# A change to a kernel

A Trainium2 kernel in raw Bass. Each change is traced through the code before it is run; then its result is given, and at the end why.

## The inputs

From the reference program:

~~~python
kernel_name = 'mk_early_fusion_embed_d1_tok_img768_r4_804004'
~~~

The reference program's inputs, by name, type and shape:

~~~text
x: float32 [64, 3, 64, 64]
x_txt: int32 [64, 77]
mask_BS_i1_0: int32 [64, 77]
pos_BS: int32 [64, 77]
mask_BS_i0_1: int32 [64, 77]
itok_BS_0_3: int32 [64, 77]
itok_BS_0_9: int32 [64, 77]
L0_tok_W: float32 [192, 768]
L0_tok_b: float32 [192]
L0_txt_W_word: float32 [30522, 192]
L0_txt_W_type: float32 [2, 192]
L0_txt_W_pos: float32 [128, 192]
L0_txt_W_match_ent: float32 [2, 192]
L0_txt_W_sf_ent: float32 [4, 192]
L0_txt_W_match_tok: float32 [2, 192]
L0_txt_W_sf_tok: float32 [4, 192]
L0_txt_W_etype: float32 [10, 192]
L0_txt_W_atype_ent: float32 [2, 192]
L0_txt_W_amatch: float32 [4, 192]
L0_txt_ln_gamma: float32 [192]
L0_txt_ln_beta: float32 [192]
L0_attn_w_qkv: float32 [192, 768]
L0_attn_temp: float32 [12, 1]
L0_attn_w_out: float32 [768, 192]
L0_attn_b_out: float32 [192]
L0_ffn_P: float32 [8, 192, 16]
L0_ffn_C: float32 [8, 64, 16]
L0_ffn_W1: float32 [8, 64, 16, 32]
L0_ffn_b1: float32 [8, 64, 32]
L0_ffn_W2: float32 [8, 64, 32, 16]
L0_ffn_b2: float32 [8, 64, 16]
L0_ffn_G1: float32 [128, 64]
L0_ffn_g1b: float32 [64]
L0_ffn_G2: float32 [64, 192]
L0_ffn_g2b: float32 [192]
~~~

## The kernel

This version passes the check below. Parts that the changes do not touch are left out, as marked.

~~~python
from contextlib import ExitStack
import numpy as np
import concourse.bass as bass
from concourse import mybir
from concourse.alu_op_type import AluOpType as ALU
ACT = mybir.ActivationFunctionType
AX = mybir.AxisListType
F32 = mybir.dt.float32
BF16 = mybir.dt.bfloat16
I32 = mybir.dt.int32
B = 64
NI, NT = 16, 77
N = NI + NT
TOK = B * N
D = 192
D1 = D - 128
KIN = 768
KC = KIN // 128
JJ = 11
TT = 112
SMALL = 26
HEADS, DH = 12, 64
INNER = HEADS * DH
CH = INNER // 128
UB = 4
UT = UB * N
ST = 124
SUB = UT // ST
UNITS = B // UB
S, R, M, H, G = 8, 16, 64, 32, 64
E = S * M
TN = 496
TILES = TOK // TN
TSUB = TN // ST
EB, KH = M // 16, H // 8
PAIRS = S // 2
BLOCKS = 2 * EB
QUADS = BLOCKS * PAIRS
ZP = [0, 0, 0, 1, 1, 2]
WP = [0, 1, 2, 0, 1, 0]
ZROWS = 6 * R + 3
SENTINEL = -3.0e38
LATE = 28200
ARENA = 38840
# ... lines 45 to 70 stand in the diff
    with ExitStack() as ctx:
        def sem(name):
            return ctx.enter_context(nc.semaphore(name))
        def sb(name, shape, dt=F32):
            return ctx.enter_context(nc.sbuf_tensor(name, shape, dt))
        h0 = nc.dram_tensor("h0_scratch", (TOK, D), F32, kind="Internal").ap()
        h1d = nc.dram_tensor("h1_scratch", (TOK, D), F32, kind="Internal").ap()
        zq = nc.dram_tensor("z_parts", (3, S * R, TOK), BF16, kind="Internal").ap()
        bq = nc.dram_tensor("bias_codes", (S * R, TOK), F32, kind="Internal").ap()
        gq = nc.dram_tensor("gates", (E, TOK), F32, kind="Internal").ap()
        ident = sb("ident", [128, 128])
        w1s = sb("w1_stack", [ZROWS, E * H], BF16)
        w2p = sb("w2_pad", [128, S * 16, 32])
        b2p = sb("b2_pad", [128, PAIRS, 32])
        g1w = sb("g1w", [128, G])
        g1b = sb("g1b", [G, 1])
        g2w = sb("g2w", [G + 1, D])
        arena = sb("arena", [128, ARENA])
        class Carver:
            def __init__(self, start=0, end=ARENA):
                self.at, self.end = start, end
            def __call__(self, rows, shape, dt=F32):
                words = int(np.prod(shape)) * (2 if dt == BF16 else 4)
                words = -(-words // 4)
                ap = arena[0:rows, self.at:self.at + words]
                self.at += words
                assert self.at <= self.end, self.at
                if dt != F32:
                    ap = ap.bitcast(dt)
                if len(shape) > 1:
                    names = "abcd"[:len(shape)]
# ... lines 102 to 112 stand in the diff
        w1f = cr(128, [2048])
        w1r = cr(128, [2048])
        b1r = cr(32, [512])
        w2f = cr(128, [EB, S, KH * R])
        wtok = c1(128, [KC, D])
        tokb = c1(1, [D])
        ones_row = c1(1, [128])
        wpos = c1(128, [D])
        wsmall = c1(SMALL, [D])
        rowidx = c1(SMALL, [1])
        iota_i = c1(128, [1], I32)
        iota_f = c1(128, [1])
        widx = c1(TT, [JJ * 4], I32)
        wnow = c1(TT, [2, 4], I32)
        pos_ids = c1(128, [B * NT], I32)
        small_ids = c1(SMALL, [B * NT], I32)
        word = c1(TT, [2, 4, D])
        ohp = c1(128, [2, 4, TT])
        ohs = c1(SMALL, [2, 4, TT])
        emb = c1(TT, [2, 4 * D])
        tst = c1(TT, [4, 6])
        tmv = c1(TT, [4, 2])
        tve = c1(TT, [4])
        trs = c1(TT, [4])
        tneg = c1(TT, [4])
        mhalf = c1(TT, [4])
        tnorm = c1(TT, [2, 4, D])
        tgam = c1(TT, [D])
# ... lines 141 to 144 left out
        b1f = c1(32, [EB, 128])
# ... lines 146 to 161 left out
        attended_end = c2.at
# ... lines 163 to 182 left out
        prc = c2(128, [1])
        pi = c2(128, [N + 1])
        pss = c2(128, [1])
        pse = c2(128, [1])
        rsc = c2(128, [CH, UB])
        dots = c2(128, [CH, UB])
        dsc = c2(128, [CH, UB])
        dmi = c2(128, [CH, UB])
        natt = c2(128, [CH, UB])
        h1 = c2(ST, [SUB, D])
        zf = c2(128, [UT])
        zr = c2(128, [UT])
        zh = c2(128, [3, UT], BF16)
        sc = c2(ST, [SUB, S, M + 8])
        v8 = c2(ST, [SUB, S, 8])
        v4 = c2(ST, [SUB, S, 8])
        mr = c2(ST, [SUB, S, M + 8])
        sd = c2(ST, [SUB, E])
        se = c2(ST, [SUB, E])
        gu = c2(ST, [SUB, E])
        gs = c2(ST, [SUB, S])
        gr = c2(ST, [SUB, S])
        gg = c2(ST, [SUB, E])
        ct = Carver(LATE, LATE + 3 * 1024 + 3 * 256)
        gh = ct(128, [4, UT])
        bt = ct(128, [UT])
        c3 = Carver()
        gst = c3(128, [2, PAIRS, TN])
# ... lines 211 to 217 stand in the diff
        y1 = c3(G + 1, [TN])
        bias_t = c3(128, [TN])
        h1t = c3(ST, [TSUB, D])
        outt = c3(ST, [2, TSUB, D])
        s_w = sem("weights_loaded")
        s_w1f, s_w2f, s_b2f = sem("w1_raw_loaded"), sem("w2_raw_loaded"), sem("b2_raw_loaded")
        s_const = sem("pool_constants")
        s_cstd = sem("dve_constants")
        s_zero = sem("constants_zeroed")
        s_wc, s_ws = sem("w1_cast_to_part"), sem("w1_rest_taken")
        s_bc = sem("b2_placed")
        s_w2c = sem("w2_placed")
        s_stack = sem("w1_stack_written")
        s_xt = sem("patches_loaded")
        s_tl = sem("text_tables_loaded")
        s_ix = sem("word_ids_loaded")
        s_tneg, s_xm = sem("means_negated"), sem("mean_taken_off")
        s_word = [sem("words_gathered0"), sem("words_gathered1")]
        s_oh, s_tps, s_emb, s_tst = sem("onehots_made"), sem("table_rows_summed"), sem("emb_summed"), sem("text_stats")
        s_tmv, s_tve, s_trs, s_tn = sem("text_moments"), sem("text_var_eps"), sem("text_rstd"), sem("text_normed")
        s_tmul, s_to = sem("text_scaled"), sem("text_ready")
        s_todma = [sem("text_stored0"), sem("text_stored1")]
        s_ips, s_iev = sem("image_summed"), sem("image_copied")
        s_idma = [sem("image_stored0"), sem("image_stored1")]
        s_w2l = sem("attention_weights_loaded")
        s_c2 = sem("attention_constants")
        s_c2d = sem("attention_constants_dve")
        s_x0, s_xr, s_xb = sem("x0_loaded"), sem("residual_loaded"), sem("residual_biased")
# ... lines 246 to 254 left out
        s_nm, s_inv, s_L = sem("norms_floored"), sem("norms_inverted"), sem("head_weights")
        s_lg, s_lt, s_lm, s_pe = sem("logits"), sem("logits_tempered"), sem("logits_max"), sem("logits_exp")
        s_pr, s_pi, s_ps, s_pse, s_pix = (sem("pi_recip"), sem("pi_made"), sem("pi_sum"), sem("pi_sum_eps"),
                                          sem("pi_complete"))
        s_pb = sem("pi_spread")
        s_wpi, s_rsc = sem("w_pi"), sem("pi_scale_copied")
        s_w2pi = sem("w2_pi")
        s_dt, s_ds, s_dm, s_na = sem("dots_summed"), sem("dots_scaled"), sem("dots_negated"), sem("neg_attn")
        s_o, s_hp, s_h1, s_h1d = sem("attended"), sem("out_product"), sem("h1_ready"), sem("h1_stored")
        s_z, s_zf, s_z1, s_zr, s_z2, s_z3, s_zd = (sem("z_product"), sem("z_copied"), sem("z_part1"), sem("z_rest"),
                                                   sem("z_part2"), sem("z_part3"), sem("z_stored"))
        s_sp, s_sc, s_v8, s_v4, s_mr = (sem("scores"), sem("scores_copied"), sem("top8"), sem("top4"),
                                        sem("chosen_marked"))
        s_sd, s_se, s_gu, s_gs, s_gr, s_gg = (sem("scores_shifted"), sem("scores_exp"), sem("gates_raw"),
                                              sem("gates_summed"), sem("gates_recip"), sem("gates_ready"))
        s_gt, s_gc, s_gd = sem("gates_transposed"), sem("gates_copied"), sem("gates_stored")
        s_gl = [sem(f"gates_loaded{q}") for q in range(2)]
        s_zl = [sem(f"codes_loaded{q}") for q in range(2)]
        s_ones = sem("one_rows_set")
        s_hp1, s_hid = sem("hidden_product"), sem("hidden_gelu")
        s_gat, s_pg = sem("hidden_gated"), sem("hidden_gated_by_pool")
        s_code, s_comb = sem("chunk_decoded"), sem("code_copied")
        s_f1, s_y1, s_f2, s_out = sem("g1_product"), sem("g1_gelu"), sem("g2_product"), sem("out_added")
        s_h1l, s_od = sem("h1_loaded"), [sem("out_stored0"), sem("out_stored1")]
        def wait_apart(eng, *waits):
            held = [(sm, v if isinstance(v, int) else eng.to_reg(v)) for sm, v in waits]
            if any(not isinstance(v, int) for _, v in held):
# ... lines 282 to 288 stand in the diff
            return (s * KH + k) * EB + hb
        h0_b = h0.rearrange("(b n) d -> b n d", b=B)
        h0_u = h0.rearrange("(u s p) d -> u p s d", s=SUB, p=ST)
        h1_u = h1d.rearrange("(u s p) d -> u p s d", s=SUB, p=ST)
        h1_t = h1d.rearrange("(u s p) d -> u p s d", s=TSUB, p=ST)
        out_t = t["out"].rearrange("b n d -> (b n) d").rearrange("(u s p) d -> u p s d", s=TSUB, p=ST)
        gq_w = gq.rearrange("(q e) t -> e q t", e=128)
        gq_r = gq.rearrange("(j o m) t -> o m j t", j=PAIRS, o=2)
        zq_r = zq.rearrange("p (j o r) t -> p o r j t", j=PAIRS, o=2)
        def units_first(ap, e):
            return ap.rearrange("p (e k m h) -> p e k h m", e=EB, k=KH, m=16)[:, e]
        def stacked(ap, e):
            return ap.rearrange("p (k h e m) -> p e k h m", e=EB, k=KH, m=16)[:, e]
        s_wnow = sem("word_indices_placed")
        s_bp, s_bt, s_bd, s_bl = (sem("bias_product"), sem("bias_copied"), sem("bias_stored"),
                                  sem("bias_loaded"))
        s_cb = sem("bias_added")
        def stage1_over(eng):
            eng.wait_ge(s_todma[0], 64 * 6)
            eng.wait_ge(s_todma[1], 64 * 5)
            eng.wait_ge(s_idma[0], 16 * 4)
            eng.wait_ge(s_idma[1], 16 * 4)
            eng.wait_ge(s_ws, 2)
            eng.wait_ge(s_bc, 1)
            eng.wait_ge(s_w2c, 1)
        def has(u):
            return not isinstance(u, int) or 0 <= u < UNITS
# ... lines 316 to 321 left out
        block = ctx.enter_context(nc.Block())
        @block.sync
        def _(sp):
# ... lines 325 to 327 left out
            sp.dma_start(pos_ids, t["pos_ids"][0:1, :].to_broadcast([128, B * NT])).then_inc(s_tl, 16)
            sp.dma_start(wpos, t["w_pos"]).then_inc(s_tl, 16)
            sp.dma_start(wsmall, t["w_small"]).then_inc(s_tl, 16)
            sp.dma_start(tgam, t["gamma"][0:1, :].to_broadcast([TT, D])).then_inc(s_tl, 16)
            sp.dma_start(tbet, t["beta"][0:1, :].to_broadcast([TT, D])).then_inc(s_tl, 16)
# ... lines 333 to 335 left out
            for s in range(S):
                sp.dma_start(b1f[KH * s:KH * s + KH],
                             t["b1"][16 * s:16 * s + 16].rearrange("(e k) x -> k e x", e=EB)).then_inc(s_w1f, 16)
            sp.dma_start(b2f, t["b2"]).then_inc(s_b2f, 16)
            sp.dma_start(g1w[:], t["g1"]).then_inc(s_w, 16)
            sp.dma_start(g1b[:], t["g1b"]).then_inc(s_w, 16)
            sp.dma_start(g2w[0:G], t["g2"]).then_inc(s_w, 16)
            sp.dma_start(g2w[G:G + 1], t["g2b"]).then_inc(s_w, 16)
# ... lines 344 to 346 left out
            sp.dma_start(bout, t["b_out"][0:1, :].to_broadcast([ST, D])).then_inc(s_w2l, 16)
# ... lines 348 to 363 left out
            w2_from = t["w2"].rearrange("(m g a) (s e x) -> a e g m s x", m=16, a=2, s=S, e=EB)
            for a in range(2):
                for e in range(EB):
                    for g in range(EB):
# ... lines 368 to 406 left out
            for i in range(6):
                sp.dma_start(w1s[R * i:R * i + R].rearrange("r (s x) -> r s x", s=S),
                             w1h[:, WP[i]]).then_inc(s_stack, 16)
            for p in range(3):
                sp.dma_start(w1s[6 * R + p:6 * R + p + 1], b1h[:, p]).then_inc(s_stack, 16)
# ... lines 412 to 417 left out
            def load_codes(tile, half):
                for i in range(6):
                    sp.dma_start(zst[R * i:R * i + R, half],
                                 zq_r[ZP[i], half, :, :, bass.ds(tile * TN, TN)]).then_inc(s_zl[half], 16)
            def load_gates(tile, o):
                for h in range(2):
                    sp.dma_start(gst[64 * h:64 * h + 64, o],
                                 gq_r[o, :, :, bass.ds(tile * TN, TN)]).then_inc(s_gl[o], 16)
# ... lines 426 to 435 left out
            def load_bias(tile):
                wait_apart(sp, (s_cb, tile))
                sp.dma_start(bias_t, bq[:, bass.ds(tile * TN, TN)]).then_inc(s_bl, 16)
            def load_h1(tile):
                wait_apart(sp, (s_out, TSUB // 2 * tile))
                sp.dma_start(h1t, h1_t[tile]).then_inc(s_h1l, 16)
            def store_out(tile, par):
                wait_apart(sp, (s_out, TSUB // 2 * (tile + 1)))
# ... lines 444 to 448 left out
            def refill(tile, o):
                wait_apart(sp, (s_hp1, DUOS * (tile - 1) + DUOS // 2 * (o + 1)))
                load_codes(tile, o)
                last = DUOS // 2 * (o + 1) - 1
                wait_apart(sp, (s_gat, dve_gated(tile - 1, last)), (s_pg, pool_gated(tile - 1, last)))
# ... lines 454 to 456 left out
            with sp.Fori(0, (TILES - 2) // 2) as i:
# ... lines 458 to 464 left out
            load_bias(TILES - 1)
            store_out(TILES - 2, 0)
            load_h1(TILES - 1)
            store_out(TILES - 1, 1)
            for par in range(2):
                wait_apart(sp, (s_od[par], 16 * (TILES // 2 + 1)))
        @block.gpsimd
        def _(pool):
# ... lines 473 to 532 left out
            def shift(u, s):
                pool.wait_ge(s_v8, SUB * u + s + 1)
                wait(pool, s_se, SUB * u)
                p_.tensor_tensor(sd[:, s].rearrange("p (a b) -> p a b", a=S), sc[:, s, :, 0:M],
                                 v8[:, s, :, 0:1].to_broadcast([ST, S, M]), ALU.subtract).then_inc(s_sd, 1)
            def gates(u, s):
                pool.wait_ge(s_gr, SUB * u + s + 1)
                wait(pool, s_gt, SUB * u)
                p_.tensor_tensor(gg[:, s].rearrange("p (a b) -> p a b", a=S),
                                 gu[:, s].rearrange("p (a b) -> p a b", a=S),
                                 gr[:, s].unsqueeze(2).to_broadcast([ST, S, M]), ALU.mult).then_inc(s_gg, 1)
            def w2_pi(u, c):
                pool.wait_ge(s_wpi, CH * u + c + 1)
                p_.tensor_tensor(w2pi[:, c], wpi[:, c], wv[:, c], ALU.mult).then_inc(s_w2pi, 1)
            def attended(u, c):
# ... lines 548 to 551 left out
                p_.tensor_tensor(o, o, natt[:, c].unsqueeze(2).to_broadcast([128, UB, N]), ALU.mult).then_inc(s_o, 1)
            def residual_biased(u):
                pool.wait_ge(s_xr, 16 * (u + 1))
                wait(pool, s_h1, u)
                p_.tensor_tensor(xb, xr, bout.unsqueeze(1).to_broadcast([ST, SUB, D]), ALU.add).then_inc(s_xb, 1)
            def pass_pool(i):
                a, b, g = i, i - 1, i - 2
                if has(g):
                    rstd("G", g, EPS_LN)
# ... lines 561 to 597 left out
            p_.memset(y1[G:G + 1], 1.0).then_inc(s_ones, 1)
            def gate_duo(tile, duo):
                quad, a = divmod(duo, 2)
                block, j = divmod(quad, PAIRS)
                if duo == first_pool[block // EB]:
                    pool.wait_ge(s_gl[block // EB], 32 * (tile + 1))
                if first_of_half_block(duo, POOL_DUOS):
                    wait(pool, s_code, QUADS * tile + PAIRS * (block - 2) + 2 * a + 2)
                pool.wait_ge(s_hid, DUOS * tile + duo + 1)
                p_.tensor_tensor(gated[:, block % 2, j, 2 * a:2 * a + 2], hid[:, POOL_DUOS.index(duo) % 2],
                                 gst[:, block // EB, j].unsqueeze(1).to_broadcast([128, 2, TN]),
                                 ALU.mult).then_inc(s_pg, 1)
            def add_bias(tile):
                wait_apart(pool, (s_comb, tile + 1), (s_bl, 16 * (tile + 1)))
                p_.tensor_tensor(code, comb, bias_t, ALU.add).then_inc(s_cb, 1)
            first_pool = [min(d for d in POOL_DUOS if d >= DUOS // 2 * o) for o in range(2)]
            def pool_tile(tile, first):
                for duo in POOL_DUOS:
                    gate_duo(tile, duo)
                    if duo == BIAS_AFTER and not first:
                        add_bias(tile - 1)
            pool_tile(0, True)
            with pool.Fori(1, TILES) as tile:
                pool_tile(tile, False)
            add_bias(TILES - 1)
        @block.scalar
        def _(act):
            a_ = nc.scalar
            def image(k):
                act.wait_ge(s_ips, k + 1)
                wait(act, s_idma[k % 2], 16 * (k // 2))
                a_.copy(img[:, k % 2], banks[k % 2][:, 0:D]).then_inc(s_iev, 1)
                act.wait_ge(s_iev, k + 1)
                act.dma_start(h0_b[8 * k:8 * k + 8, 0:NI, :], img[:, k % 2]).then_inc(s_idma[k % 2], 16)
            def mean_off(jj):
                act.wait_ge(s_tneg, jj + 1)
                wait(act, s_tmul, jj - 1)
                for bb in range(4):
                    last = a_.activation(tnorm[:, jj % 2, bb], emb[:, jj % 2, D * bb:D * bb + D], ACT.Identity,
                                         bias=tneg[:, bb:bb + 1])
                last.then_inc(s_xm, 1)
            def b2_placed():
                for o in range(2):
                    rows = slice(64 * o, 64 * o + 64)
                    last = a_.copy(b2p[rows, :, 16 * o:16 * o + 16], b2f[rows])
                last.then_inc(s_bc, 1)
            for jj in range(JJ):
# ... lines 645 to 651 left out
                if jj == 7:
                    act.wait_ge(s_w1f, 16 * (S + 1))
                    for e in range(EB):
                        a_.copy(stacked(w1h[:, 0], e), units_first(w1f, e))
                    a_.copy(b1h[:, 0].rearrange("p (h x) -> p h x", h=8),
# ... lines 657 to 660 left out
                if jj == 8:
                    act.wait_ge(s_w2f, 16 * 2 * EB * EB)
                    w2v = w2f.rearrange("p g (j o) (k r) -> p g o j k r", o=2, r=R)
                    w2o = w2p[:].rearrange("p (j o k g) c -> p g o j k c", j=PAIRS, o=2, k=KH)
                    for g in range(EB):
                        for o in range(2):
                            last = a_.copy(w2o[:, g, o, :, :, 16 * o:16 * o + 16], w2v[:, g, o])
                    last.then_inc(s_w2c, 1)
                if jj == 9:
                    act.wait_ge(s_ws, 1)
                    a_.copy(w1h[:, 1], w1r)
                    a_.copy(b1h[:, 1], b1r).then_inc(s_wc, 1)
            stage1_over(act)
            def xT(k, u):
                act.wait_ge(s_tp[k], u + 1)
                a_.copy(xt0[k], banks[0][:, 0:UT])
                a_.copy(xt1[k], banks[1][0:D1, 0:UT]).then_inc(s_xt_[k], 1)
            def w_copy(u, c):
                act.wait_ge(s_wp, CH * u + c + 1)
                wait(act, s_w2pi, CH * (u - 1) + c + 1)
                src = pair0[:, c % 2, 0:UT]
                a_.copy(wv[:, c], src).then_inc(s_wv, 1)
                for b in range(UB):
                    last = a_.activation(wsq[:, c, N * b:N * b + N], src[:, N * b:N * b + N], ACT.Square,
                                         accum_out=n2[:, c, b:b + 1])
                last.then_inc(s_wsq, 1)
            def copy_bias(u):
                act.wait_ge(s_bp, u + 1)
                wait(act, s_bd, 16 * u)
                a_.copy(bt, pair1[:, 0, 0:UT]).then_inc(s_bt, 1)
            def z_copies(u):
# ... lines 692 to 694 left out
                a_.copy(zf, pair1[:, 1, 0:UT]).then_inc(s_zf, 1)
                a_.copy(zh[:, 0], pair1[:, 1, 0:UT]).then_inc(s_z1, 1)
            def z_part2(u):
                act.wait_ge(s_zr, u + 1)
                a_.copy(zh[:, 1], zr).then_inc(s_z2, 1)
            def scores_copy(u, s):
# ... lines 701 to 703 left out
                a_.copy(sc[:, s, :, 0:M], banks[2][0:ST, :].rearrange("p (a b) -> p a b", a=S)).then_inc(s_sc, 1)
            def logits_exp(u):
                act.wait_ge(s_lm, u + 1)
                a_.activation(pe_, lg, ACT.Exp, bias=nmax, accum_out=psm).then_inc(s_pe, 1)
            def scores_exp(u, s):
                act.wait_ge(s_sd, SUB * u + s + 1)
                wait(act, s_gu, SUB * u)
                a_.activation(se[:, s], sd[:, s], ACT.Exp).then_inc(s_se, 1)
            def gates_copy(u, s):
# ... lines 713 to 716 left out
                a_.copy(gh[:, :, ST * s:ST * s + ST],
                        gt_bank(s)[:, 0:4 * ST].rearrange("p (a b) -> p a b", a=4)).then_inc(s_gc, 1)
            def pass_act(i):
# ... lines 720 to 722 left out
                if has(g):
                    xT("G", g)
# ... lines 725 to 730 left out
                        if c < SUB:
                            scores_copy(g, c)
                        if c == 1:
                            z_part2(g)
                            scores_exp(g, 0)
                        if c == 4:
                            scores_exp(g, 1)
                if has(g - 1):
                    copy_bias(g - 1)
                if has(g):
                    scores_exp(g, 2)
                    gates_copy(g, 0)
                if has(a):
                    logits_exp(a)
                if has(g):
                    gates_copy(g, 1)
                    gates_copy(g, 2)
            for i in range(4):
                if i == 2:
                    act.wait_ge(s_stack, 16 * 9)
                pass_act(i)
            with act.Fori(4, UNITS) as i:
                pass_act(i)
            for i in range(UNITS, UNITS + 2):
                pass_act(i)
            copy_bias(UNITS - 1)
            stage2_over(act)
            act.wait_ge(s_ones, 2)
# ... lines 759 to 777 stand in the diff
                    gelu(tile, duo)
                    if not first:
                        if duo == 9:
                            copy_code(tile - 1)
                        if duo == 2 * OUT1_AT + 5:
                            gelu_out(tile - 1)
            tile_act(0, True)
            with act.Fori(1, TILES) as tile:
                tile_act(tile, False)
            copy_code(TILES - 1)
            gelu_out(TILES - 1)
        @block.vector
        def _(dve):
            v_ = nc.vector
            v_.memset(ident[:], 0.0)
            v_.memset(tempc, 0.0)
            v_.memset(cbd, 0.0)
            v_.memset(maskh, 1.0)
            v_.memset(headsel, 0.0)
            v_.memset(b2p[:], 0.0)
            v_.memset(w2p[:], 0.0).then_inc(s_zero, 1)
            dve.wait_ge(s_const, 1)
            v_.tensor_copy(iota_f, iota_i).then_inc(s_cstd, 1)
            dve.wait_ge(s_tl, 16 * 7)
            v_.tensor_scalar(small_ids[0:2], small_ids[0:2], 0, None, ALU.is_gt).then_inc(s_cstd, 1)
            dve.wait_ge(s_cstd, 2)
            def onehots(jj, par):
# ... lines 805 to 809 left out
            def scaled(jj, par):
                dve.wait_ge(s_xm, jj + 1)
                dve.wait_ge(s_trs, jj + 1)
                for bb in range(4):
                    last = v_.scalar_tensor_tensor(out=tmul[:, bb], in0=tnorm[:, par, bb], scalar=trs[:, bb:bb + 1],
                                                   in1=tgam, op0=ALU.mult, op1=ALU.mult)
                last.then_inc(s_tmul, 1)
            def shifted(jj, par):
                dve.wait_ge(s_tmul, jj + 1)
                wait(dve, s_todma[par], use_count(jj, par))
                v_.tensor_tensor(tout[:, par], tmul, tbet.unsqueeze(1).to_broadcast([TT, 4, D]),
                                 ALU.add).then_inc(s_to, 1)
            def use_count(jj, par):
                if isinstance(jj, int):
                    return 64 * (jj // 2)
                return 32 * (jj - par)
            def text_step(jj, par):
                old = not isinstance(jj, int) or jj > 0
                if not isinstance(jj, int) or jj + 1 < JJ:
                    onehots(jj + 1, 1 - par)
                dve.wait_ge(s_tps, jj + 1)
                if isinstance(jj, int):
# ... lines 832 to 834 left out
                v_.tensor_tensor(emb[:, par].rearrange("p (a b) -> p a b", a=2),
                                 (pair0, pair1)[par][0:TT, :, 0:2 * D],
# ... lines 837 to 850 left out
                v_.tensor_scalar(tneg, tmv[:, :, 0], -1.0, None, ALU.mult).then_inc(s_tneg, 1)
# ... lines 852 to 860 left out
            for e in range(EB):
# ... lines 862 to 885 left out
            def norm(k, u, src, s):
# ... lines 887 to 889 left out
                one = v_.tensor_scalar(xn[k][:, s], src[:, s], mv[k][:, s, 0:1], rs[k][:, s:s + 1],
                                       ALU.subtract, ALU.mult)
# ... lines 892 to 907 left out
            def raw(u, s):
# ... lines 909 to 912 left out
                v_.scalar_tensor_tensor(out=gu[:, s].rearrange("p (a b) -> p a b", a=S), in0=mr[:, s, :, 0:M],
                                        scalar=CHOSEN, in1=se[:, s].rearrange("p (a b) -> p a b", a=S),
                                        op0=ALU.is_equal, op1=ALU.mult).then_inc(s_gu, 1)
# ... lines 916 to 924 left out
            def pi_made(u):
                dve.wait_ge(s_pr, u + 1)
                v_.tensor_scalar(pi[:, 0:N], pe_, prc, None, ALU.mult).then_inc(s_pi, 1)
# ... lines 928 to 936 left out
            def w_pi(u, c):
                dve.wait_ge(s_pb, CH * u + c + 1)
                pb = pair0[:, c % 2, 0:UB * (N + 1)].rearrange("p (b n) -> p b n", b=UB)
                v_.tensor_tensor(wpi[:, c].rearrange("p (b n) -> p b n", b=UB),
                                 wv[:, c].rearrange("p (b n) -> p b n", b=UB), pb[:, :, 0:N],
                                 ALU.mult).then_inc(s_wpi, 1)
# ... lines 943 to 947 left out
            def neg_attn(u):
                dve.wait_ge(s_dt, CH * (u + 1))
                dve.wait_ge(s_rsc, CH * (u + 1))
                v_.tensor_tensor(dsc, dots, rsc, ALU.mult).then_inc(s_ds, 1)
                dve.wait_ge(s_ds, u + 1)
                v_.tensor_scalar(dmi, dsc, -1.0, -1.0, ALU.mult, ALU.add).then_inc(s_dm, 1)
# ... lines 954 to 961 left out
            def head_weights(u):
                dve.wait_ge(s_inv, u + 1)
                for b in range(UB):
                    last = v_.tensor_tensor(lsel[:, b, :, 0:HEADS], maskh,
                                            inv[:, :, b:b + 1].to_broadcast([128, CH, HEADS]), ALU.mult)
                last.then_inc(s_L, 1)
            def logits_max(u):
                dve.wait_ge(s_lg, u + 1)
                v_.tensor_scalar(lg, pair1[:, 0, 0:N], tempc, None, ALU.mult).then_inc(s_lt, 1)
                dve.wait_ge(s_lt, u + 1)
                v_.tensor_reduce(nmax, lg, AX.X, ALU.max, negate=True).then_inc(s_lm, 1)
            def residual(u, half):
                if half == 0:
# ... lines 975 to 977 left out
                    v_.tensor_tensor(h1[:, 0:2], banks[3][0:ST, 0:2 * D].rearrange("p (a b) -> p a b", a=2),
                                     xb[:, 0:2], ALU.add)
                else:
                    v_.tensor_tensor(h1[:, 2], banks[2][0:ST, 0:D], xb[:, 2], ALU.add).then_inc(s_h1, 1)
            def pass_dve(i):
# ... lines 983 to 985 left out
                if has(g):
                    bn_aggr("G", g)
                if has(b):
                    w_pi(b, 1)
                if has(g):
                    for s in range(SUB):
                        norm("G", g, h1, s)
                if has(g) and not has(b):
                    v_.memset(zst[96:ZROWS], 1.0).then_inc(s_ones, 1)
# ... lines 995 to 1046 left out
                    pi_complete(a)
                if has(a + 1):
                    for s in range(SUB):
                        norm("A", a + 1, x0, s)
                if has(b):
                    residual(b, 0)
                    residual(b, 1)
                if has(b):
                    dve.wait_ge(s_h1, b + 1)
                    bn_stats("G", b, h1)
            dve.wait_ge(s_x0, 16)
            bn_stats("A", 0, x0)
            bn_aggr("A", 0)
            for s in range(SUB):
                norm("A", 0, x0, s)
            for i in range(4):
                pass_dve(i)
            with dve.Fori(4, UNITS - 1) as i:
                pass_dve(i)
            for i in range(UNITS - 1, UNITS + 2):
                pass_dve(i)
            stage2_over(dve)
            first_dve = [min(d for d in DVE_LIST if d >= DUOS // 2 * o) for o in range(2)]
            def gate_duo(tile, duo):
                quad, a = divmod(duo, 2)
                block, j = divmod(quad, PAIRS)
                if duo == first_dve[block // EB]:
                    dve.wait_ge(s_gl[block // EB], 32 * (tile + 1))
# ... lines 1075 to 1083 stand in the diff
                    dve.wait_ge(s_h1l, 16 * (tile + 1))
                    if isinstance(tile, int):
                        dve.wait_ge(s_od[par], 16 * (tile // 2 + 1))
# ... lines 1087 to 1093 stand in the diff
                    if duo not in POOL_DUOS:
                        gate_duo(tile, duo)
                    if not first:
                        for half in range(2):
                            if duo == 2 * OUT2_AT[half] + 3:
                                add_out(tile - 1, half, 1 - par)
            tile_dve(0, 0, True)
            with dve.Fori(0, (TILES - 2) // 2) as i:
                for k in range(2):
                    tile_dve(2 * i + 1 + k, 1 - k, False)
            tile_dve(TILES - 1, 1, False)
            add_out(TILES - 1, 0, 1)
            add_out(TILES - 1, 1, 1)
        @block.tensor
        def _(pe):
            t_ = nc.tensor
            def image(k):
                wait(pe, s_iev, k - 1)
                for c in range(KC):
                    t_.matmul(banks[k % 2][:, 0:D], xt[:, c, 128 * k:128 * k + 128], wtok[:, c],
                              start=(c == 0), stop=False)
                t_.matmul(banks[k % 2][:, 0:D], ones_row, tokb, start=False, stop=True).then_inc(s_ips, 1)
            def tables(jj, par):
                pe.wait_ge(s_oh, jj + 1)
                wait(pe, s_emb, jj - 1)
                for bb in range(4):
                    o = (pair0, pair1)[par][0:TT, bb // 2, D * (bb % 2):D * (bb % 2) + D]
                    t_.matmul(o, ohp[:, par, bb], wpos, start=True, stop=False)
                    last = t_.matmul(o, ohs[:, par, bb], wsmall, start=False, stop=True)
# ... lines 1123 to 1140 left out
            def transposes(k, u, other_done):
                pe.wait_ge(s_xn[k], u + 1)
                wait(pe, *other_done)
                for s in range(SUB):
                    t_.transpose(banks[0][:, ST * s:ST * s + ST], xn[k][:, s, 0:128], ident[0:ST, 0:ST])
                    last = t_.transpose(banks[1][0:D1, ST * s:ST * s + ST], xn[k][:, s, 128:D],
                                        ident[0:ST, 0:ST])
                last.then_inc(s_tp[k], 1)
            def w_product(u, c):
# ... lines 1150 to 1155 left out
                o = pair0[:, c % 2, 0:UT]
                t_.matmul(o, wq0[:, 128 * c:128 * c + 128], xt0["A"], start=True, stop=False)
                t_.matmul(o, wq1[:, 128 * c:128 * c + 128], xt1["A"], start=False, stop=True).then_inc(s_wp, 1)
            def bias(u):
                pe.wait_ge(s_gc, SUB * (u + 1))
                wait(pe, s_lt, u + 3 if has(u + 2) else UNITS)
                for j in range(PAIRS):
                    mm = t_.matmul(pair1[32 * j:32 * j + 32, 0, 0:UT], b2p[:, j], gh[:, j], start=True, stop=True)
                mm.then_inc(s_bp, 1)
            def z_product(u):
                pe.wait_ge(s_xt_["G"], u + 1)
                wait(pe, s_gc, SUB * u)
                t_.matmul(pair1[:, 1, 0:UT], pz0, xt0["G"], start=True, stop=False)
                t_.matmul(pair1[:, 1, 0:UT], pz1, xt1["G"], start=False, stop=True).then_inc(s_z, 1)
            def scores(u, s):
# ... lines 1171 to 1174 left out
                t_.matmul(banks[2][0:ST, :], zf[:, ST * s:ST * s + ST], cbd, start=True, stop=True).then_inc(s_sp, 1)
            def logits(u):
                pe.wait_ge(s_L, u + 1)
                wait(pe, s_bt, u - 2)
                for b in range(UB):
                    for c in range(CH):
                        last = t_.matmul(pair1[32 * b:32 * b + 32, 0, 0:N], lsel[:, b, c],
                                         wsq[:, c, N * b:N * b + N], start=(c == 0), stop=(c == CH - 1))
                last.then_inc(s_lg, 1)
            def spread_pi(u, c):
# ... lines 1185 to 1189 left out
                for b in range(UB):
                    last = t_.matmul(pair0[:, c % 2, (N + 1) * b:(N + 1) * (b + 1)], headsel[:, b, c],
                                     pi, start=True, stop=True)
                last.then_inc(s_pb, 1)
            def gates_transposed(u, s):
                pe.wait_ge(s_z1, u + 1)
                pe.wait_ge(s_gg, SUB * u + s + 1)
                for q in range(4):
                    last = t_.transpose(gt_bank(s)[:, ST * q:ST * q + ST], gg[:, s, 128 * q:128 * q + 128],
                                        ident[0:ST, 0:ST])
                last.then_inc(s_gt, 1)
            def out_product(u, s):
# ... lines 1202 to 1206 left out
                o = banks[3][0:ST, D * s:D * s + D] if s < 2 else banks[2][0:ST, 0:D]
                for c in range(CH):
                    last = t_.matmul(o, wpi[:, c, ST * s:ST * s + ST], wout[:, c], start=(c == 0), stop=(c == CH - 1))
                if s == 2:
                    last.then_inc(s_hp, 1)
            def pass_pe(i):
# ... lines 1213 to 1222 left out
                if has(g):
                    transposes("G", g, (s_xt_["A"], a + 1) if has(a) else gates_read)
# ... lines 1225 to 1231 left out
                        w_product(a, c)
                    if has(g) and c < SUB:
                        scores(g, c)
                if has(g - 1):
                    bias(g - 1)
                if has(b):
                    out_product(b, 0)
                if has(g):
                    gates_transposed(g, 0)
                if has(a):
                    logits(a)
                if has(b):
                    out_product(b, 1)
                if has(g):
                    gates_transposed(g, 1)
                if has(b):
                    out_product(b, 2)
                if has(g):
                    gates_transposed(g, 2)
            for i in range(4):
                pass_pe(i)
            with pe.Fori(4, UNITS) as i:
                pass_pe(i)
            for i in range(UNITS, UNITS + 2):
                pass_pe(i)
            bias(UNITS - 1)
            pe.wait_ge(s_bt, UNITS)
            pe.wait_ge(s_gc, SUB * UNITS)
# ... lines 1260 to 1276 stand in the diff
                if k % 2 == 0:
                    needed = 2 * (PAIRS * block + PAIRS - 1) + k // 2
                    pe.wait_ge(s_gat, dve_gated(tile, needed))
                    pe.wait_ge(s_pg, pool_gated(tile, needed))
                if k == 0 and block == 0:
                    wait(pe, s_comb, tile)
                o, eb = divmod(block, EB)
                for j in range(PAIRS):
                    mm = t_.matmul(code_bank[32 * j:32 * j + 32, 0:TN], w2p[:, chunk(2 * j + o, eb, k)],
# ... lines 1286 to 1302 stand in the diff
                def hidden_ahead(quad, ahead):
                    duo = 2 * quad + ahead
                    if duo < DUOS:
                        hidden(tile, duo)
                    elif not last:
                        hidden(tile + 1, duo - DUOS)
                def decode_next(quad):
                    block, k = divmod(quad - PAIRS, KH)
                    if block >= 0:
                        decode(tile, block, k)
                    elif not first:
                        decode(tile - 1, BLOCKS - 1, k)
                for quad in range(QUADS):
                    hidden_ahead(quad, AHEAD)
                    hidden_ahead(quad, AHEAD + 1)
# ... lines 1318 to 1327 stand in the diff
            with pe.Fori(1, TILES - 1) as tile:
                tile_pe(tile, False, False)
# ... lines 1330 to 1338 stand in the diff
    a = {k: np.ascontiguousarray(v) for k, v in inputs.items()}
    def ids(x):
        return x.reshape(4, 16, 11, 7).transpose(2, 0, 1, 3)
    m10, m01 = a["mask_BS_i1_0"], a["mask_BS_i0_1"]
    i3, i9 = a["itok_BS_0_3"], a["itok_BS_0_9"]
    tables = [("L0_txt_W_type", m10), ("L0_txt_W_match_tok", m10), ("L0_txt_W_match_ent", m01),
              ("L0_txt_W_sf_tok", i3), ("L0_txt_W_sf_ent", i3), ("L0_txt_W_etype", i9),
              ("L0_txt_W_atype_ent", m10)]
    rows = [a[n].shape[0] for n, _ in tables]
    arrays = {
        "x": a["x"].reshape(64, 3, 4, 16, 4, 16).transpose(1, 3, 5, 0, 2, 4).reshape(768, 1024),
        "tok_w": a["L0_tok_W"].T,
        "tok_b": a["L0_tok_b"].reshape(1, -1),
        "word_ids": ids(a["x_txt"]).transpose(2, 3, 0, 1).reshape(112, 44),
        "pos_ids": ids(a["pos_BS"]).reshape(1, -1),
        "small_ids": np.concatenate([np.repeat(ids(i).reshape(1, -1), r, 0) for (_, i), r in zip(tables, rows)]),
        "row_index": np.concatenate([np.arange(r) for r in rows]).astype(np.float32).reshape(-1, 1),
        "w_word": a["L0_txt_W_word"],
        "w_pos": a["L0_txt_W_pos"],
        "w_small": np.concatenate([a[n] for n, _ in tables]),
        "gamma": a["L0_txt_ln_gamma"].reshape(1, -1),
        "beta": a["L0_txt_ln_beta"].reshape(1, -1),
        "w_qkv": a["L0_attn_w_qkv"],
        "temp": a["L0_attn_temp"],
        "w_out": a["L0_attn_w_out"],
        "b_out": a["L0_attn_b_out"].reshape(1, -1),
        "pz": a["L0_ffn_P"].transpose(1, 0, 2).reshape(192, 128),
# ... lines 1366 to 1385 left out
~~~

## The check

Each version is built for the chip and then run in the instruction-level simulator with its race detector on. The run must end, and the outputs must be finite and agree with the reference within bounds. A version can fail by a data race, a semaphore race, a deadlock, NaN or inf, wrong values, a read of memory that it has not written, or a refusal by the build. The simulator fills memory that was never written with NaN and refuses most reads of bytes that still belong to an earlier tile.

## Change 1, to the kernel above

~~~diff
--- before.py
+++ after.py
@@ -45,26 +45,46 @@
 CHOSEN = 3.0e38
 EPS_TXT, EPS_LN = 1e-12, 1e-5
 DUOS = 2 * QUADS
-POOL_DUOS = [d for d in range(DUOS) if d % 11 in (2, 5, 8, 10) and d != 32]
+POOL_DUOS = [d for d in range(DUOS) if d % 3 == 0]
 DVE_LIST = [d for d in range(DUOS) if d not in POOL_DUOS]
-DVE_DUOS = len(DVE_LIST)
-RING = [d % 3 for d in range(DUOS - 4)] + [0, 1, 0, 2]
+RING = 7
 AHEAD = 4
 BIAS_AFTER = 10
 OUT1_AT, OUT2_AT = 8, (11, 13)
+def ring_slots():
+    slots = []
+    for d in range(DUOS):
+        slots += [(d, 0), (d, 1)]
+        for q, name in ((OUT1_AT, "f1"), (OUT2_AT[0], "f2_0"), (OUT2_AT[1], "f2_1")):
+            if d == 2 * q + AHEAD + 1:
+                slots.append((name, 0))
+    return slots + [None] * (-len(slots) % RING)
+SLOTS = ring_slots()
+SLOT_OF = {x: i for i, x in enumerate(SLOTS) if x}
+WRAPS = [d for d in range(DUOS) if SLOT_OF[d, 0] % RING == RING - 1]
+SPLIT = [d for d in DVE_LIST if d % 2 == 0 or d in WRAPS]
+DVE_GATES = len(DVE_LIST) + len(SPLIT)
 def wait(eng, sem, value):
     if isinstance(value, int) and value <= 0:
         return
     eng.wait_ge(sem, value)
-def dve_gated(tile, duo):
-    return DVE_DUOS * tile + sum(d not in POOL_DUOS for d in range(duo + 1))
+def dve_gated(tile, duo, piece=1):
+    before = sum(1 + (d in SPLIT) for d in DVE_LIST if d < duo)
+    own = 0 if duo not in DVE_LIST else 1 + piece if duo in SPLIT else 1
+    return DVE_GATES * tile + before + own
 def pool_gated(tile, duo):
     return len(POOL_DUOS) * tile + sum(d <= duo for d in POOL_DUOS)
-def same_buffer_before(tile, duo):
-    for d in range(duo - 1, -1, -1):
-        if RING[d] == RING[duo]:
-            return tile, d
-    return tile - 1, max(d for d in range(DUOS) if RING[d] == RING[duo])
+def bank_of(x):
+    return SLOT_OF[x] % RING
+def bank_user_before(tile, x):
+    at = SLOT_OF[x] - RING
+    while True:
+        if at < 0:
+            at, tile = at + len(SLOTS), tile - 1
+        user = SLOTS[at]
+        if user and not (isinstance(tile, int) and tile <= 0 and isinstance(user[0], str)):
+            return tile, user
+        at -= RING
 def first_of_half_block(duo, mine):
     return not any(d in mine for d in range(duo - duo % 8 + duo % 2, duo, 2))
 def build(nc, t):
@@ -102,11 +122,10 @@
                     ap = ap.rearrange(f"p ({' '.join(names)}) -> p {' '.join(names)}",
                                       **{n: k for n, k in zip(names, shape)})
                 return ap
-        pair2 = ctx.enter_context(nc.psum_tensor("pair2", [128, 2, 512], F32))
-        banks = [pair2[:, 0], pair2[:, 1]]
-        pair0 = ctx.enter_context(nc.psum_tensor("pair0", [128, 2, 512], F32))
-        pair1 = ctx.enter_context(nc.psum_tensor("pair1", [128, 2, 512], F32))
-        banks += [ctx.enter_context(nc.psum_tensor(f"bank{i}", [128, 512], F32)) for i in range(6, 8)]
+        ring = ctx.enter_context(nc.psum_tensor("ring", [128, RING, 512], F32))
+        code_bank = ctx.enter_context(nc.psum_tensor("code", [128, 512], F32))
+        pair0, pair1 = ring[:, 0:2], ring[:, 2:4]
+        banks = [ring[:, 4], ring[:, 5], ring[:, 6], code_bank]
         c1 = Carver(0, LATE)
         xt = c1(128, [KC, B * NI])
         cr = Carver(c1.at - KC * B * NI, c1.at + 512)
@@ -211,7 +230,6 @@
         zst = c3(ZROWS, [2, PAIRS, TN], BF16)
         assert c3.at <= attended_end
         hid = c3(128, [2, 2, TN])
-        hidv = c3(128, [3, 2, TN])
         gated = c3(128, [2, PAIRS, KH, TN])
         comb = c3(128, [TN])
         code = c3(128, [TN])
@@ -282,7 +300,12 @@
                 eng.wait_ge(s_const, 1)
             for sm, v in held:
                 wait(eng, sm, v)
-        ring, code_bank, out_bank = (pair0, pair1, pair2), banks[3], banks[2]
+        def duo_banks(duo):
+            low = bank_of((duo, 0))
+            assert duo not in WRAPS
+            return ring[:, low:low + 2, 0:TN]
+        def duo_bank(duo, k):
+            return ring[:, bank_of((duo, k)), 0:TN]
         def gt_bank(s):
             return (banks[0], banks[1], pair1[:, 1])[s]
         def chunk(s, hb, k):
@@ -759,19 +782,25 @@
             act.wait_ge(s_w, 64)
             def gelu(tile, duo):
                 act.wait_ge(s_hp1, DUOS * tile + duo + 1)
-                product = ring[RING[duo]][:, :, 0:TN]
+                to_pool = hid[:, POOL_DUOS.index(duo) % 2] if duo in POOL_DUOS else None
                 if duo in POOL_DUOS:
                     wait(act, s_pg, pool_gated(tile, duo) - 2)
-                    a_.activation(hid[:, POOL_DUOS.index(duo) % 2], product, ACT.Gelu_apprx_tanh).then_inc(s_hid, 1)
+                if duo in WRAPS:
+                    for k in range(2):
+                        product = duo_bank(duo, k)
+                        last = a_.activation(product if to_pool is None else to_pool[:, k], product,
+                                             ACT.Gelu_apprx_tanh)
+                    last.then_inc(s_hid, 1)
                 else:
-                    wait(act, s_gat, dve_gated(tile, duo) - 3)
-                    a_.activation(hidv[:, DVE_LIST.index(duo) % 3], product, ACT.Gelu_apprx_tanh).then_inc(s_hid, 1)
+                    product = duo_banks(duo)
+                    a_.activation(product if to_pool is None else to_pool, product,
+                                  ACT.Gelu_apprx_tanh).then_inc(s_hid, 1)
             def copy_code(tile):
                 act.wait_ge(s_code, QUADS * (tile + 1))
                 a_.copy(comb, code_bank[:, 0:TN]).then_inc(s_comb, 1)
             def gelu_out(tile):
                 act.wait_ge(s_f1, tile + 1)
-                a_.activation(y1[0:G], out_bank[0:G, 0:TN], ACT.Gelu_apprx_tanh,
+                a_.activation(y1[0:G], ring[0:G, bank_of(("f1", 0)), 0:TN], ACT.Gelu_apprx_tanh,
                               bias=g1b[:]).then_inc(s_y1, 1)
             def tile_act(tile, first):
                 for duo in range(DUOS):
@@ -1075,9 +1104,14 @@
                 if first_of_half_block(duo, DVE_LIST):
                     wait(dve, s_code, QUADS * tile + PAIRS * (block - 2) + 2 * a + 2)
                 dve.wait_ge(s_hid, DUOS * tile + duo + 1)
-                v_.tensor_tensor(gated[:, block % 2, j, 2 * a:2 * a + 2], hidv[:, DVE_LIST.index(duo) % 3],
-                                 gst[:, block // EB, j].unsqueeze(1).to_broadcast([128, 2, TN]),
-                                 ALU.mult).then_inc(s_gat, 1)
+                if duo in SPLIT:
+                    for k in range(2):
+                        v_.tensor_tensor(gated[:, block % 2, j, 2 * a + k], duo_bank(duo, k),
+                                         gst[:, block // EB, j], ALU.mult).then_inc(s_gat, 1)
+                else:
+                    v_.tensor_tensor(gated[:, block % 2, j, 2 * a:2 * a + 2], duo_banks(duo),
+                                     gst[:, block // EB, j].unsqueeze(1).to_broadcast([128, 2, TN]),
+                                     ALU.mult).then_inc(s_gat, 1)
             def add_out(tile, half, par):
                 dve.wait_ge(s_f2, 2 * tile + half + 1)
                 if half == 0:
@@ -1087,7 +1121,7 @@
                     else:
                         wait(dve, s_od[par], 8 * (tile - par) + 16)
                 v_.tensor_tensor(outt[:, par, 2 * half:2 * half + 2],
-                                 out_bank[0:ST, 0:2 * D].rearrange("p (a b) -> p a b", a=2),
+                                 ring[0:ST, bank_of((f"f2_{half}", 0)), 0:2 * D].rearrange("p (a b) -> p a b", a=2),
                                  h1t[:, 2 * half:2 * half + 2], ALU.add).then_inc(s_out, 1)
             def tile_dve(tile, par, first):
                 for duo in range(DUOS):
@@ -1260,17 +1294,28 @@
             pe.wait_ge(s_stack, 16 * 9)
             pe.wait_ge(s_ones, 1)
             pe.wait_ge(s_w, 64)
+            def bank_free(tile, x):
+                before, (user, piece) = bank_user_before(tile, x)
+                if user == "f1":
+                    wait(pe, s_y1, before)
+                elif user == "f2_0":
+                    wait(pe, s_out, 2 * before - 1)
+                elif user == "f2_1":
+                    wait(pe, s_out, 2 * before)
+                elif user in POOL_DUOS:
+                    wait(pe, s_hid, DUOS * before + user + 1)
+                else:
+                    wait(pe, s_gat, dve_gated(before, user, piece))
             def hidden(tile, duo):
                 quad, a = divmod(duo, 2)
                 block, j = divmod(quad, PAIRS)
                 o, hb = divmod(block, EB)
                 if duo % (DUOS // 2) == 0:
                     pe.wait_ge(s_zl[o], 96 * (tile + 1))
-                before = same_buffer_before(tile, duo)
-                wait(pe, s_hid, DUOS * before[0] + before[1] + 1)
                 for k in range(2):
+                    bank_free(tile, (duo, k))
                     x = chunk(2 * j + o, hb, 2 * a + k) * 128
-                    mm = t_.matmul(ring[RING[duo]][:, k, 0:TN], w1s[:, x:x + 128], zst[:, o, j],
+                    mm = t_.matmul(duo_bank(duo, k), w1s[:, x:x + 128], zst[:, o, j],
                                    start=True, stop=True)
                 mm.then_inc(s_hp1, 1)
             def decode(tile, block, k):
@@ -1286,17 +1331,20 @@
                                    gated[:, block % 2, j, k], start=(block == 0 and k == 0),
                                    stop=(block == BLOCKS - 1 and k == KH - 1), skip_group_check=True)
                 mm.then_inc(s_code, 1)
-            def out1(tile):
+            def out1(tile, during):
+                if during is not None:
+                    bank_free(during, ("f1", 0))
                 pe.wait_ge(s_cb, tile + 1)
                 pe.wait_ge(s_h1l, 16 * (tile + 1))
-                t_.matmul(out_bank[0:G, 0:TN], g1w[:], code, start=True, stop=True).then_inc(s_f1, 1)
-            def out2(tile, half):
+                t_.matmul(ring[0:G, bank_of(("f1", 0)), 0:TN], g1w[:], code, start=True, stop=True).then_inc(s_f1, 1)
+            def out2(tile, half, during):
+                at = (f"f2_{half}", 0)
+                if during is not None:
+                    bank_free(during, at)
                 pe.wait_ge(s_y1, tile + 1)
-                if half == 1:
-                    pe.wait_ge(s_out, 2 * tile + 1)
                 for k in range(2):
                     x = ST * (2 * half + k)
-                    mm = t_.matmul(out_bank[0:ST, D * k:D * k + D], y1[:, x:x + ST], g2w[:],
+                    mm = t_.matmul(ring[0:ST, bank_of(at), D * k:D * k + D], y1[:, x:x + ST], g2w[:],
                                    start=True, stop=True)
                 mm.then_inc(s_f2, 1)
             def tile_pe(tile, first, last):
@@ -1318,10 +1366,10 @@
                     decode_next(quad)
                     if not first:
                         if quad == OUT1_AT:
-                            out1(tile - 1)
+                            out1(tile - 1, tile)
                         for half in range(2):
                             if quad == OUT2_AT[half]:
-                                out2(tile - 1, half)
+                                out2(tile - 1, half, tile)
             for duo in range(AHEAD):
                 hidden(0, duo)
             tile_pe(0, True, False)
@@ -1330,9 +1378,9 @@
             tile_pe(TILES - 1, False, True)
             for k in range(KH):
                 decode(TILES - 1, BLOCKS - 1, k)
-            out1(TILES - 1)
-            out2(TILES - 1, 0)
-            out2(TILES - 1, 1)
+            out1(TILES - 1, None)
+            out2(TILES - 1, 0, None)
+            out2(TILES - 1, 1, None)
 def kernel(**inputs):
     import concourse.bacc as bacc
     from concourse.bass_utils import run_bass_kernel_spmd as run
~~~

### Trace

1. The diff in order, without judgement.
 - Constants: `POOL_DUOS` becomes the multiples of 3, `RING` becomes 7, and `SLOTS`, `WRAPS`, `SPLIT` and `DVE_GATES` are new. `BIAS_AFTER = 10` is kept.
 - Helpers: `dve_gated` counts split pieces on `s_gat`; `bank_user_before` replaces `same_buffer_before`.
 - PSUM: one `ring` tensor of 7 banks plus `code_bank`. `pair0`, `pair1` and `banks` become views.
 - SBUF: `hidv` is removed, so `gated`, `comb`, `code`, `y1` and the rest move down.
 - ACT `gelu`: DVE duos are activated in place in PSUM, and wrapped duos in two pieces. `gelu_out` reads ring bank "f1".
 - DVE `gate_duo` reads PSUM, in two pieces for `SPLIT`. `add_out` reads the "f2" banks.
 - PE: `bank_free` waits on `s_y1`, `s_out`, `s_hid` or `s_gat`. `out1` and `out2` take a `during`, and the `s_out` wait inside `out2` goes.

2. Numbers. EB = 4, KH = 4, PAIRS = 4, BLOCKS = 8, QUADS = 32, DUOS = 64. `POOL_DUOS` is 0, 3, 6, 9, 12, ..., 63, which is 22 duos; DVE has 42. Slots: (d,0) is 2d up to d = 21, then "f1" at 44. It is 2d+1 for 22 to 27, then "f2_0" at 57. It is 2d+2 for 28 to 31, then "f2_1" at 66, and 2d+3 after that. Duo 63 holds 129 and 130, and two `None` entries pad to 133 = 19·7. "f1" is bank 2, "f2_0" bank 1, "f2_1" bank 3. `WRAPS` is 3, 10, 17, 27, 30, 33, 40, 47, 54, 61.

3. Does PSUM fit, and are the operands legal? `[128, 7, 512]` F32 is 14 KiB per partition and the code bank 2 KiB: 16 KiB, exactly the eight banks. Each matmul output stays in one bank. ScalarE writes fp32 in place, which the Trainium skill's PSUM page permits (4-byte dtypes). The DVE multiply has one PSUM input and `gst` from SBUF, within that page's limit of one PSUM tensor input. `duo_banks` asserts on wrapped duos, but `gelu` branches on `WRAPS` and every wrapped DVE duo is in `SPLIT`, so the assertion is not hit.

4. Does the PE issue order match the slot order? At quad q the PE issues duos 2q+4 and 2q+5, then the decode, then `out1` at q = 8 (after duo 21), `out2` at 11 (after 27) and at 13 (after 31). `ring_slots` inserts after `2 * q + AHEAD + 1` = 21, 27, 31. They agree.

5. Is a bank rewritten before its reader ends?
 - Tile 0, duo 4: slot 8, back to slot 1 = (0,1). Duo 0 is Pool's, so the wait is `s_hid >= 1`, after gelu read both banks.
 - Tile 0, duo 5 (DVE, slots 10 and 11): slot 3 = (1,1), and slot 4 = (2,0). Duo 2 is split, so piece 0 gives `dve_gated(0,2,0)` = 1 + 1 = 2: duo 1 once, then the first piece of duo 2. Correct.
 - Tile 1, duo 0: slot 0 − 7 + 133 = 126 = (61,1) of tile 0; 61 is a split DVE duo, so piece 1 is awaited.
 - Slots 5 and 6 reach 131 and 132, which are `None`, and step back to 124 and 125. No wrapped search meets an "f" slot, so the symbolic `tile - 1` cannot yield an empty wait for tile 0.
 - Slot 51, (25,0), after "f1": `s_y1 >= tile`, which `gelu_out(tile - 1)` supplies. Inside tile 0 the string users are skipped and slot 37 is used.
 These counts close.

6. Stage change: `bank[2]` is now ring bank 6, and duo 3 of tile 0 writes it early. Its last readers are `scores_copy` and `residual`. The gates of the last unit derive from both, and the PE waits `s_gc >= SUB * UNITS` first. Bank 2 is covered by `s_bt >= UNITS`. No open access is visible here.

7. Who consumes the new `POOL_DUOS` values? `gate_duo`, `first_pool`, `first_of_half_block` and `pool_gated` all recompute from the list. `POOL_DUOS.index(duo) % 2` with `pool_gated(tile, duo) - 2` keeps two `hid` buffers. One other use compares against a constant:
 `for duo in POOL_DUOS: gate_duo(tile, duo); if duo == BIAS_AFTER and not first: add_bias(tile - 1)`.
 Can `duo` equal 10? The old list held 10, since 10 % 11 = 10. The new list runs 9, 12, and 10 % 3 = 1. The equality never holds, so `add_bias` is never reached inside `pool_tile`, for any tile.

8. Is there another call? Only `add_bias(TILES - 1)` after the Pool loop. It carries the only printed `then_inc(s_cb, 1)`. So `s_cb` stays 0 throughout the Pool loop.

9. Who waits on `s_cb`? In `tile_pe(1)` at quad 8, `out1(0, 1)` does `pe.wait_ge(s_cb, tile + 1)` = 1. The PE halts after hidden duo 21 and the decode of that quad. ACT can finish gelu up to duo 21, `copy_code(0)` having gone at duo 9, and then `gelu_out(0)` waits `s_f1 >= 1`, which `out1(0)` would have raised. DVE finishes duos up to 20 and waits `s_hid` for 22. Pool in tile 1 finishes duo 21 and, at duo 24, waits `s_hid >= 64 + 25`, which needs a hidden product the stopped PE never issues. The final `add_bias` lies behind that. The cycle is PE → `s_cb` → Pool loop end → `s_hid` → ACT → `s_hp1`/`s_f1` → PE.

10. Does tile 0 stop sooner? Hidden duo 2q+5 needs duo 2q+2 gated in part. At the start of a block b, gating needs `s_code` of 4b − 6 for a = 0; at least 4b − 5 decodes precede it. For a = 1 the need is 4b − 4, met by the decode of quad q − 5 with q ≥ 4b. Tile 0 flows, with `first` so no `out1`.

11. Is there a fault ahead of the halt? The two gelu pieces of a wrapped duo signal on the second only; the Trainium skill gives ScalarE a strict FIFO queue. The bank waits of step 5 cover both pieces. The removed `s_out` wait in `out2` belonged to a shared bank; "f2_0" and "f2_1" now sit in banks 1 and 3. Dropping `hidv` only lowers addresses; the stage-over guards for `y1` are in left-out lines.

12. Weighing: the bank rotation holds in every count made. The missing bias addition is certain on every schedule and stops the PE in tile 1. The forecast is a deadlock.

Verdict before the run: it deadlocks (chance of passing: 3 in 100).

### Result

The version deadlocked.

~~~text
DeadlockException: Deadlock detected!
simulate(): machine quiescent with 8 timeline(s) still parked — deadlock:
  Core 0: PL waits for PE, PE waits for PL.
  The program has branches, so an instruction said to be still to come may never run.
  Core 0: PL is stuck at I-1317 (RegisterAlu, just before kernel.py:630): chunk_decoded (Sem212) is 37 and must be >= 38. PE I-6173 (Matmult, kernel.py:1330) adds 1 on each pass of its loop, and PE is stuck in that loop at I-6336; 67 more instructions would add to it.
  Core 0: PE is stuck at I-6336 (RegisterAlu, just before kernel.py:1339): bias_added (Sem226) is 0 and must be >= 1. PL I-1404 (TensorTensor, kernel.py:635) would add 1, but comes 40 instructions after I-1317, where PL is stuck.
  Core 0: SP is stuck at I-7280 (FusedRegOps, just before kernel.py:461): bias_added (Sem226) is 0 and must be >= 1. PL I-1404 (TensorTensor, kernel.py:635) would add 1, but comes 40 instructions after I-1317, where PL is stuck.
  Core 0: DVE is stuck at I-4155 (TensorTensor, kernel.py:1109): hidden_gelu (Sem209) is 86 and must be >= 87. ACT I-2203 (Activation, kernel.py:796) adds 1 on each pass of its loop, and ACT is stuck in that loop at I-2315; 63 more instructions would add to it.
  Core 0: ACT is stuck at I-2315 (Activation, kernel.py:803): g1_product (Sem214) is 0 and must be >= 1. PE I-6338 (Matmult, kernel.py:1339) would add 1, but com
~~~

## Trying a fix

Steps 7 to 9 found it: `BIAS_AFTER = 10` matches no Pool duo, so PE sees bias_added 0, not 1. PL stops at duo 24 on chunk_decoded 37 against 38, ahead of step 9's `s_hid` wait. A multiple of 3 after `copy_code` and before `out1` is needed; 9 is nearest.

~~~diff
--- before.py
+++ after.py
@@ -50,5 +50,5 @@
 RING = 7
 AHEAD = 4
-BIAS_AFTER = 10
+BIAS_AFTER = 9
 OUT1_AT, OUT2_AT = 8, (11, 13)
 def ring_slots():
~~~

Pool now reaches `add_bias(tile - 1)` after duo 9. The ACT copy it needs follows gelu 9 and the decode at quad 3, whose bank waits reach back only to duo 8. `out1` at quad 8 then sees `s_cb`. The main risk is a later count the halt hid: bank 1 reused by duo 31 needs `s_out` 2·tile − 1, bank 3 reused by duo 35 needs 2·tile, and both additions come in time. The left-out SP order is likely unaffected. Chance of passing: 88 in 100.

The patched version passed the check.

The run confirms that the halt at `out1` is gone and that no second fault lay behind it in the simulator; the patched version was not run on a chip. The patch cures the fault and gives up no part of the change. "after `copy_code`" is not needed: by the printed waits `gelu` for duo 9 needs Pool gated only through duo 3, so by those waits 3 or 6 would serve too; neither was run. The forecast's word on SP's order rests on left-out lines.

## Why change 1 failed

The deciding rule comes from the code: a wait cannot be met when its only increment comes, in the order of the engine that makes it, after a wait for work that the first engine issues only past its own wait. PE waits for `s_cb` at `out1`, and Pool reaches the addition only past duo 24, which needs a decode that PE issues after `out1`. Before the change the old list held 10, since 10 % 11 = 10, so the addition was emitted inside the Pool loop. A chip would hang too, since the Trainium skill's page on debugging hangs lists unsatisfiable semaphore waits as a cause; not run.

The trace in hindsight. Steps 7 to 9 decided it.

Step 9 is false where it says Pool "at duo 24, waits `s_hid >= 64 + 25`". `gate_duo` waits first on `s_code`, so Pool depends on PE directly, and the stated cycle is wrong in its link "Pool loop end → `s_hid` → ACT". Its DVE and ACT positions agree with the message.

The run reaching tile 1 bears out step 10's claim that tile 0 flows. Step 10's "the decode of quad q − 5" holds only as a count of decodes from 0: `decode_next` issues that decode in quad q − 1. Its "Hidden duo 2q+5 needs duo 2q+2 gated in part" is false as a general statement: where duo 2q+2 is Pool's, as 6 is, `bank_free` waits only on `s_hid`, and hidden duo 23 needs both pieces of duo 20. The claim that tile 0 flows does not suffer. The pass of the patched version, which differs from the failing one only in `BIAS_AFTER`, supports the bank counts of step 5. Step 11 left the stage-over guards to unprinted lines.

To carry over. When a change rewrites a list of indices, find every constant compared for equality with its members, and check that it is still a member and which semaphore increments the branch emits.
